# A change to a kernel

A Trainium2 kernel in raw Bass. Each change is traced through the code before it is run; then its result is given, and at the end why.

## The inputs

From the reference program:

~~~python
kernel_name = 'mk_gnn_preln_d1_gnn_r64_1d95f7'
_drawn_inputs = setup_inputs
def setup_inputs(seed: int=0):
    np.random.seed(seed)
    _w = jnp.asarray
    def _rec_inputs():
        import jax
        import jax.numpy as jnp
        _gk = jax.random.key(seed)
        x = -0.0009044 + 1 * jax.random.normal(jax.random.fold_in(_gk, 1), (100000, 32), jnp.float32)
        src = jax.random.randint(jax.random.fold_in(_gk, 2), (25000,), 0, 100000, jnp.int32)
        dst = jnp.minimum((100000 * jax.random.uniform(jax.random.fold_in(_gk, 3), (25000,)) ** 2.0).astype(jnp.int32), 99999)
        _o = jnp.argsort(dst, stable=True)
        src = src[_o]
        dst = dst[_o]
        edge_attr3_2x32 = -8.16379e-05 + 0.999858 * jax.random.normal(jax.random.fold_in(_gk, 12), (25000, 2, 32), jnp.float32)
        return (x, src, dst, edge_attr3_2x32)
    x, src, dst, edge_attr3_2x32 = _rec_inputs()
    def _L0_gnn_setup():
        import jax, jax.numpy as jnp
        import numpy as np
        N = 50000
        E = 25000
        H = 2
        F = 32
        IN = 32
        OUT = 32
        NEG_SLOPE = 0.2
        key = jax.random.key(seed)
        ks = jax.random.split(key, 11)
        s = 0.1
        return {'feat': jax.random.normal(ks[0], (N, IN), jnp.float32), 'r_feat': jax.random.normal(ks[1], (E, H, F), jnp.float32), 'src': jax.random.randint(ks[2], (E,), 0, N), 'dst': jax.random.randint(ks[3], (E,), 0, N), 'W1': jax.random.normal(ks[4], (IN, OUT), jnp.float32) * s, 'b1': jnp.zeros((OUT,), jnp.float32), 'W2s': jax.random.normal(ks[5], (IN, H * F), jnp.float32) * s, 'b2s': jnp.zeros((H * F,), jnp.float32), 'W2d': jax.random.normal(ks[6], (IN, H * F), jnp.float32) * s, 'b2d': jnp.zeros((H * F,), jnp.float32), 'attn': jax.random.normal(ks[7], (1, H, F), jnp.float32) * s}
    _L0_gnn_all = _L0_gnn_setup()
    _L0_gnn_in = {k: v for k, v in _L0_gnn_all.items() if k in ('W1', 'b1', 'W2s', 'b2s', 'W2d', 'b2d', 'attn')}
    del _L0_gnn_all
    return {'x': x, 'src': src, 'dst': dst, 'edge_attr3_2x32': edge_attr3_2x32, 'L0_gnn_W1': _L0_gnn_in['W1'], 'L0_gnn_b1': _L0_gnn_in['b1'], 'L0_gnn_W2s': _L0_gnn_in['W2s'], 'L0_gnn_b2s': _L0_gnn_in['b2s'], 'L0_gnn_W2d': _L0_gnn_in['W2d'], 'L0_gnn_b2d': _L0_gnn_in['b2d'], 'L0_gnn_attn': _L0_gnn_in['attn']}
def setup_inputs(seed=0):
    import zlib
    import numpy as np
    out = dict(_drawn_inputs(seed))
    spreads = {'L0_gnn_b1': (0.0, 0.1), 'L0_gnn_b2s': (0.0, 0.8), 'L0_gnn_b2d': (0.0, 0.8)}
    factors = {'edge_attr3_2x32': 8.0, 'L0_gnn_W2s': 8.0, 'L0_gnn_W2d': 8.0, 'L0_gnn_attn': 8.0}
    for name, (base, spread) in spreads.items():
        noise = np.random.default_rng([zlib.crc32(name.encode()), seed]).standard_normal(out[name].shape)
        drawn = base * np.exp(spread * noise) if base else spread * noise
        out[name] = jnp.asarray(drawn.astype(out[name].dtype))
    for name, factor in factors.items():
        out[name] = (out[name] * factor).astype(out[name].dtype)
    return out
~~~

## The kernel

This version passes the check below. Parts that the changes do not touch are left out, as marked.

~~~python
import concourse.bass as bass
from concourse import mybir
from contextlib import ExitStack
def gnn_kernel(nc, x, src, dst, edge_attr, W1, b1, W2s, b2s, W2d, b2d, attn, out):
    fp32, bf16, i32 = mybir.dt.float32, mybir.dt.bfloat16, mybir.dt.int32
    ALU, ACT, AX = mybir.AluOpType, mybir.ActivationFunctionType, mybir.AxisListType
    ds = bass.ds
    N, F = x.shape
    E, H, _ = edge_attr.shape
    HF = H * F
    P = 128
    G = P // F
    EPS, SLOPE = 1e-5, 0.2
    C = -(-E // P)
    LASTROW = E - (P - 1) * C
    CC = 28
    K = C // CC
    assert C == K * CC
    NOWHERE = 2 * N
    COLS = (16, 12)
    OFF = (0, 16)
    UNITS = tuple([(c, min(2 * G, n - c)) for c in range(0, n, 2 * G)] for n in COLS)
    UPC = sum(len(u) for u in UNITS)
    BIG = 1.5e38
    SP_ = 2500
    SN = E // SP_
    KEY = 1 << 15
    assert SN * SP_ == E and P * C < KEY
    PN = 125
    NN = N // PN
    PA = 112
    U = 4 * G
    MU = NN // U // K
    MU0 = NN // U - (K - 1) * MU
    MN, MN0 = MU * U, MU0 * U
    assert NN == MN0 + (K - 1) * MN and MU <= MU0 and N == PN * NN
    MS = 4
    x_n = x.rearrange("(p n) f -> p n f", p=PN)
    out_n = out.rearrange("(p n) f -> p n f", p=PN)
    BIAS_STEPS = 9
    WEIGHT_DMAS = 16 * (3 * G + 4 * 3 + 1)
    r_e = edge_attr.rearrange("e h f -> e (h f)")
    ctx = ExitStack()
    with ctx:
        def sb(name, shape, dt=fp32):
            return ctx.enter_context(nc.sbuf_tensor(name, shape, dt))
        def pb(name):
            return ctx.enter_context(nc.psum_tensor(name, [P, 512], fp32))
        def sem(name):
            return ctx.enter_context(nc.semaphore(name))
        ident = sb("ident", [P, P])
        w2s_blocks = sb("w2s_blocks", [P, G * HF])
        w2d_blocks = sb("w2d_blocks", [P, G * HF])
        w1_blocks = sb("w1_blocks", [P, G * F])
        ones = sb("ones", [P, P], bf16)
        BIAS = {"b2s": (0, G * HF), "b2sd": (G * HF, 2 * G * HF), "b1": (2 * G * HF, 2 * G * HF + G * F)}
        NB = 2 * G * HF + G * F
        PARTS = (0, 32, 64)
        bias = sb("bias", [P, NB])
        bias_rest = sb("bias_rest", [P, NB])
        b2d_row = sb("b2d_row", [P, G * HF])
        bias_parts = sb("bias_parts", [P, NB], bf16)
        bias_part = sb("bias_part", [P, 3, NB], bf16)
        attn_all = sb("attn_all", [P, HF])
        eps = sb("eps", [P, 1])
        src_idx = sb("src_idx", [P, C], i32)
        dst_ext = sb("dst_ext", [P, C + 2], i32)
        dst_f = sb("dst_f", [P, C + 2])
        idx_s = [sb(f"idx_s{b}", [P, COLS[b]], i32) for b in (0, 1)]
        idx_d = [sb(f"idx_d{b}", [P, COLS[b]], i32) for b in (0, 1)]
        cont = sb("cont", [P, C])
        cnext = sb("cnext", [P, C])
# ... lines 73 to 84 left out
        whole_row = sb("whole_row", [F, 2, P])
        reset_row = sb("reset_row", [F, 2, P])
# ... lines 87 to 89 left out
        er = sb("er", [P, C, HF])
# ... lines 91 to 139 left out
        def reuse(a, b, name="xcm"):
            at = taken[name]
            taken[name] += a * b
            return flat2({"xcm": xcm, "sqm": sqm}[name])[:, at:at + a * b].rearrange("p (a b) -> p a b", b=b)
# ... lines 144 to 162 left out
        ps_om = [pb(f"ps_om{j}") for j in (0, 1)]
        ps_row = pb("ps_row")
        src_sorted = nc.dram_tensor("src_sorted", [P * C, 1], i32, kind="Internal").ap()
        dst_sorted = nc.dram_tensor("dst_sorted", [P * C, 1], i32, kind="Internal").ap()
        attr_sorted = nc.dram_tensor("attr_sorted", [P * C, HF], fp32, kind="Internal").ap()
        s_zero = sem("s_zero")
        s_idx = sem("s_idx")
        s_w = sem("s_w")
        s_attr = sem("s_attr")
        s_ident = sem("s_ident")
        s_const = sem("s_const")
        s_load = [sem(f"s_load{h}") for h in (0, 1)]
        s_store = [sem(f"s_store{h}") for h in (0, 1)]
        s_flag0 = sem("s_flag0")
        s_downs = sem("s_downs")
        s_down = sem("s_down")
        s_flag = sem("s_flag")
        s_iota = sem("s_iota")
# ... lines 181 to 184 left out
        s_piece = sem("s_piece")
        s_place = sem("s_place")
        s_col = sem("s_col")
        s_colscat = sem("s_colscat")
        s_go = sem("s_go")
        s_reload = sem("s_reload")
        s_setup = sem("s_setup")
        s_bias = sem("s_bias")
        s_whole = sem("s_whole")
        s_ends = sem("s_ends")
        s_rowt = sem("s_rowt")
        s_ring = sem("s_ring")
        s_begun = sem("s_begun")
# ... lines 198 to 260 left out
        def chunks(engine, body):
            body(0)
            with engine.Fori(1, K) as k:
                body(k)
        def chunks_and_last(engine, body):
            body(0)
            with engine.Fori(1, K - 1) as k:
                body(k)
            body(K - 1)
        def later(k):
            return not isinstance(k, int) or k > 0
        def is_last(k):
            return isinstance(k, int) and k == K - 1
        batches = [(b, i, c, n) for b in (0, 1) for i, (c, n) in enumerate(UNITS[b])]
        unit_no = {(b, i): q for q, (b, i, _, _) in enumerate(batches)}
        THIRD = ((1, 0), (0, COLS[1]))
        assert UNITS[1][0] == UNITS[0][0]
        unit_no3 = {}
        for b, _ in THIRD:
            for i in range(len(UNITS[b])):
                unit_no3[b, i] = len(unit_no3)
        def unit_end3(k, b):
            return UPC * k + unit_no3[b, len(UNITS[b]) - 1] + 1
        def biased(which):
            c0, c1 = BIAS[which]
            return bias_parts[:, c0:c1]
        def unit_end(k, b):
            return UPC * k + unit_no[b, len(UNITS[b]) - 1] + 1
        block = ctx.enter_context(nc.Block())
        @block.sync
        def _(sp):
            sp.wait_ge(s_zero, 1)
            sp.dma_start(src_idx[0:P - 1, 0:C], src[0:(P - 1) * C].rearrange("(p c) -> p c", c=C)).then_inc(s_idx, 16)
            sp.dma_start(src_idx[P - 1:P, 0:LASTROW], src[(P - 1) * C:E].rearrange("(p c) -> p c", p=1)).then_inc(s_idx, 16)
            sp.dma_start(dst_ext[0:1, 1:C + 2], dst[0:C + 1].rearrange("(p c) -> p c", p=1)).then_inc(s_idx, 16)
            inner = bass.AP(tensor=dst.tensor, offset=dst.offset + C - 1, ap=[[C, P - 2], [1, C + 2]])
            sp.dma_start(dst_ext[1:P - 1, 0:C + 2], inner).then_inc(s_idx, 16)
            sp.dma_start(dst_ext[P - 1:P, 0:LASTROW + 1],
                         dst[(P - 1) * C - 1:E].rearrange("(p c) -> p c", p=1)).then_inc(s_idx, 16)
            def move(n0, u0, u1, out_of_x):
                for p0, p1 in ((0, PA), (PA, PN)):
                    here = xm[p0:p1, u0 * U:u1 * U, :]
                    if out_of_x:
                        sp.dma_start(here, x_n[p0:p1, ds(n0 + u0 * U, (u1 - u0) * U), :]).then_inc(s_load[u0 > 0], 16)
                    else:
                        sp.dma_start(out_n[p0:p1, ds(n0 + u0 * U, (u1 - u0) * U), :], here).then_inc(s_store[u0 > 0], 16)
            move(0, 0, MS, True)
            move(0, MS, MU0, True)
            sp.wait_ge(s_zero, 2)
            for p0, p1, c in ((0, PA, C), (PA, P - 1, C), (P - 1, P, LASTROW)):
                sp.dma_start(er[p0:p1, 0:c, :],
                             r_e[p0 * C:p0 * C + (p1 - p0 - 1) * C + c, :].rearrange("(p c) j -> p c j", c=c)
                             ).then_inc(s_attr, 16)
            def turn(m, n0, units, u_end, more=True):
                for h, (u0, u1) in enumerate(((0, MS), (MS, units))):
                    sp.wait_ge(s_done, u_end - units + u1)
                    move(n0, u0, u1, False)
                    if more:
                        sp.wait_ge(s_store[h], 32 * (m + 1))
                        move(n0 + units * U, u0, u1 if h == 0 else MU, True)
            turn(0, 0, MU0, MU0)
            with sp.Fori(1, K - 1) as m:
                turn(m, (m - 1) * MN + MN0, MU, m * MU + MU0)
            turn(K - 1, (K - 2) * MN + MN0, MU, (K - 1) * MU + MU0, more=False)
        @block.gpsimd
        def _(pool):
            nc.gpsimd.memset(ident[:], 0.0).then_inc(s_ident, 1)
            pool.wait_ge(s_ident, 1)
            nc.gpsimd.affine_select(out=ident[:], in_=ident[:], compare_op=ALU.not_equal, fill=1.0, base=0,
                                    pattern=[[-1, P]], channel_multiplier=1).then_inc(s_ident, 1)
            pool.wait_ge(s_flag, 1)
            flag = pool.value_load(unsorted[0:1, 0:1], min_val=0, max_val=1)
            with pool.If(flag != 0):
                nc.gpsimd.iota(iota_i, pattern=[[1, C]], base=0, channel_multiplier=C).then_inc(s_iota, 1)
                nc.gpsimd.iota(iota_o, pattern=[[1, SP_]], base=0, channel_multiplier=0).then_inc(s_iota, 1)
                with pool.Fori(0, SN) as j:
                    nc.gpsimd.dma_start(others, dst[ds(j * SP_, SP_)].rearrange("(a c) -> a c", a=1).to_broadcast([P, SP_])
                                        ).then_inc(s_others, 16)
                    pool.wait_ge(s_piece, j + 1)
                    pool.sem_inc(s_go, 1)
                with pool.Fori(0, C) as c:
                    pool.wait_ge(s_col, 4 * c + 4)
                    pool.sem_inc(s_go, 1)
                    for sorted_, col in ((src_sorted, col_src[:]), (dst_sorted, col_dst[:]), (attr_sorted, col_attr[:])):
                        nc.gpsimd.indirect_dma_start(sorted_, bass.IndirectOffsetOnAxis(ap=col_place[:], axis=0), col, None,
                                                     bounds_check=P * C - 1, oob_is_err=False).then_inc(s_colscat, 16)
                pool.wait_ge(s_colscat, 3 * 16 * C)
                rows_of = lambda v, w: v.rearrange("(p c) w -> p (c w)", p=P)
                nc.gpsimd.dma_start(src_idx[:, 0:C], rows_of(src_sorted, 1)).then_inc(s_reload, 16)
                nc.gpsimd.dma_start(flat2(er), rows_of(attr_sorted, HF)).then_inc(s_reload, 16)
                one = lambda a, b: dst_sorted[a:b, :].rearrange("(p c) w -> p (c w)", p=1)
                nc.gpsimd.dma_start(dst_ext[0:1, 1:C + 2], one(0, C + 1)).then_inc(s_reload, 16)
                nc.gpsimd.dma_start(dst_ext[P - 1:P, 0:C + 1], one((P - 1) * C - 1, P * C)).then_inc(s_reload, 16)
                nc.gpsimd.dma_start(dst_ext[1:P - 1, 0:C + 2],
                                    bass.AP(tensor=dst_sorted.tensor, offset=dst_sorted.offset + C - 1, ap=[[C, P - 2], [1, C + 2]])
                                    ).then_inc(s_reload, 16)
            def gather(k):
                for b in (0, 1):
                    pool.wait_ge(s_ring, 2 * k + b + 1)
                    if later(k):
                        pool.wait_ge(s_ecent, 2 * k + b - 1)
                        pool.wait_ge(s_kept, 2 * k + b - 1)
                    pool.sem_inc(s_begun, 1)
                    for j in range(COLS[b]):
                        for side, idx in ((0, idx_s[b]), (1, idx_d[b])):
                            nc.gpsimd.indirect_dma_start(
                                xe[b][:, side, j, :], None, x,
                                bass.IndirectOffsetOnAxis(ap=idx[:, j:j + 1], axis=0)).then_inc(s_gather[b], 16)
            chunks(pool, gather)
            for h in (0, 1):
                pool.wait_ge(s_store[h], 32 * K)
            def scatter(k):
                for place3, (b, _) in enumerate(THIRD):
                    pool.wait_ge(s_scidx, 2 * k + place3 + 1)
                    pool.wait_ge(s_row, unit_end3(k, b))
                    pool.sem_inc(s_begun, 1)
                    for j in range(COLS[b]):
                        nc.gpsimd.indirect_dma_start(
                            out, bass.IndirectOffsetOnAxis(ap=ring[b][:, j:j + 1], axis=0),
                            rows[b][:, j, :], None, bounds_check=N - 1, oob_is_err=False).then_inc(s_scat[b], 16)
            chunks(pool, scatter)
            pool.wait_ge(s_fixs, 1)
            nc.gpsimd.indirect_dma_start(
                out, bass.IndirectOffsetOnAxis(ap=fix_idx[:], axis=0), fix_rows[:], None,
                bounds_check=N - 1, oob_is_err=False).then_inc(s_fixed, 16)
            for b in (0, 1):
                pool.wait_ge(s_scat[b], 16 * COLS[b] * K)
            pool.wait_ge(s_fixed, 16)
        @block.scalar
        def _(act):
            act.wait_ge(s_const, 1)
            for c in range(G):
                for dest, w in ((w2s_blocks, W2s), (w2d_blocks, W2d), (w1_blocks, W1)):
                    m = w.shape[1]
                    act.dma_start(dest[c * F:(c + 1) * F, c * m:(c + 1) * m], w).then_inc(s_w, 16)
            for p in PARTS:
                for dest, c0, v in ((bias, BIAS["b2s"][0], b2s), (bias, BIAS["b2sd"][0], b2s), (bias, BIAS["b1"][0], b1),
                                    (b2d_row, 0, b2d)):
                    m = v.shape[0]
                    act.dma_start(dest[p:p + 1, c0:c0 + G * m].rearrange("p (c m) -> p c m", m=m),
                                  v.rearrange("(a c m) -> a c m", a=1, c=1).to_broadcast([1, G, m])).then_inc(s_w, 16)
            act.dma_start(attn_all[:], attn.rearrange("a h f -> a (h f)").to_broadcast([P, HF])).then_inc(s_w, 16)
            def node_square(units, t):
                act.wait_ge(s_mcent, t)
                nc.scalar.activation(sqm[0:PN, 0:units * U, :], xcm[0:PN, 0:units * U, :], ACT.Square).then_inc(s_msq, 1)
            def node_sqrt(units, t):
                act.wait_ge(s_mvar, t)
                nc.scalar.activation(stdm[0:PN, 0:units * U], varm[0:PN, 0:units * U], ACT.Sqrt, scale=1.0 / F,
                                     bias=eps[0:PN, :]).then_inc(s_mstd, 1)
            def node_relu(units, u0):
                for j in units:
                    act.wait_ge(s_tm, u0 + j + 1)
                    if not isinstance(u0, int) or u0 + j - 1 > 0:
                        act.wait_ge(s_om, u0 + j - (j > 0))
                    nc.scalar.activation(htm[j % 2][:], ps_tm[:, 0:4 * PN], ACT.Relu).then_inc(s_htm, 1)
            def edge_relu(k, b, i):
                c, n = UNITS[b][i]
                q = UPC * k + unit_no[b, i]
                act.wait_ge(s_te, q + 1)
                if later(k) or unit_no[b, i] > 1:
                    act.wait_ge(s_b, q - 1)
                nc.scalar.activation(hte[unit_no[b, i] % 2][:, 0:n * 2 * F], ps_te[:, 0:n * 2 * F], ACT.Relu).then_inc(s_hte, 1)
            def edge_small(k, b, i):
                c, n = UNITS[b][i]
                q = UPC * k + unit_no[b, i]
                act.wait_ge(s_s, q + 1)
                if later(k) or unit_no[b, i]:
                    act.wait_ge(s_leak, q)
                nc.scalar.activation(small_s[:, 0:n * HF], ps_s[:, 0:n * HF], ACT.Copy,
                                     scale=SLOPE).then_inc(s_small, 1)
# ... lines 431 to 433 left out
            def chunk(k):
                for b in (0, 1):
                    t = 2 * k + b + 1
                    act.wait_ge(s_gather[b], 16 * 2 * COLS[b] * (k + 1))
                    nc.scalar.activation(base[:, ds(k * CC + OFF[b], COLS[b]), :], xe[b][:, 1, :, :],
                                         ACT.Copy).then_inc(s_kept, 1)
# ... lines 440 to 456 left out
            chunks_and_last(act, chunk)
            act.wait_ge(s_less, 1)
            nc.scalar.activation(prob[:], prob[:], ACT.Exp).then_inc(s_exp, 1)
            def third(k):
                for place3, (b, off) in enumerate(THIRD):
                    t = 2 * k + place3 + 1
                    if later(k):
                        act.wait_ge(s_run, t - 2)
                    nc.scalar.activation(
                        cont_f[b][:, :, 1:COLS[b]],
                        cont[:, ds(k * CC + off + 1, COLS[b] - 1)].rearrange("p (a c) -> p a c", a=1).to_broadcast([P, F, COLS[b] - 1]),
                        ACT.Copy).then_inc(s_contf, 1)
                    act.wait_ge(s_z, t)
                    nc.scalar.activation(z[b], z[b], ACT.Exp).then_inc(s_ez, 1)
                    act.wait_ge(s_run, t)
                    nc.scalar.activation(run_t[b], run[b][:].rearrange("p f c -> p c f"), ACT.Copy).then_inc(s_runt, 1)
                    for i, (c, n) in enumerate(UNITS[b]):
                        q = UPC * k + unit_no3[b, i]
                        act.wait_ge(s_tu, q + 1)
                        if later(k) or unit_no3[b, i]:
                            act.wait_ge(s_ou, q)
                        nc.scalar.activation(ut[:, 0:n * F], ps_te[:, 0:n * F], ACT.Copy).then_inc(s_ut, 1)
            chunks(act, third)
        @block.tensor
        def _(pe):
            pe.wait_ge(s_downs, 1)
            nc.tensor.matmul(ps_row[0:1, 0:1], downs[:], ones_col[:], start=True, stop=True).then_inc(s_down, 1)
            pe.wait_ge(s_ident, 2)
            pe.wait_ge(s_w, WEIGHT_DMAS)
            pe.wait_ge(s_const, 2)
            pe.wait_ge(s_bias, BIAS_STEPS)
            def node_units(units, t, u0):
                pe.wait_ge(s_mnorm, t)
                def transposes(j):
                    if not isinstance(u0, int) or u0 + j > 0:
                        pe.wait_ge(s_htm, u0 + j)
                    for g in range(4):
                        a = j * U + g * G
                        m = nc.tensor.transpose(ps_tm[:, g * PN:(g + 1) * PN],
                                                xcm[0:PN, a:a + G, :].rearrange("p a f -> p (a f)"),
                                                ident[0:PN, 0:PN])
                    m.then_inc(s_tm, 1)
                transposes(0)
                for j in units:
                    if j + 1 < len(units):
                        transposes(j + 1)
                    if not isinstance(u0, int) or u0 + j > 1:
                        pe.wait_ge(s_done, u0 + j - 1)
                    pe.wait_ge(s_htm, u0 + j + 1)
                    for g in range(4):
                        o = ps_om[j % 2][0:PN, g * P:(g + 1) * P]
                        nc.tensor.matmul(o, ones[:, 0:PN], biased("b1"), start=True, stop=False)
                        m = nc.tensor.matmul(o, htm[j % 2][:, g * PN:(g + 1) * PN], w1_blocks[:], start=False, stop=True)
                    m.then_inc(s_om, 1)
            pe.wait_ge(s_whole, 2)
            for w in (0, 1):
                m = nc.tensor.transpose(ps_row[0:F, w * P:(w + 1) * P], whole[:, w, :], ident[:])
            m.then_inc(s_rowt, 1)
            node_units(range(MU0), 1, 0)
            def edge_transposes(k, b, i):
                c, n = UNITS[b][i]
                q = UPC * k + unit_no[b, i]
                if later(k) or unit_no[b, i]:
                    pe.wait_ge(s_hte, q)
                for g in range(n // G):
                    for side in (0, 1):
                        m = nc.tensor.transpose(ps_te[:, (2 * g + side) * P:(2 * g + side + 1) * P],
                                                xce[b][:, side, c + g * G:c + (g + 1) * G, :].rearrange("p c f -> p (c f)"), ident[:])
                m.then_inc(s_te, 1)
            def chunk(k):
                for b in (0, 1):
                    pe.wait_ge(s_enorm, 2 * k + b + 1)
                    edge_transposes(k, b, 0)
                    for i, (c, n) in enumerate(UNITS[b]):
                        q = UPC * k + unit_no[b, i]
                        again = later(k) or unit_no[b, i]
                        if i + 1 < len(UNITS[b]):
                            edge_transposes(k, b, i + 1)
                        pe.wait_ge(s_hte, q + 1)
                        if again:
                            pe.wait_ge(s_leak, q)
                        ht = hte[unit_no[b, i] % 2]
                        hs = [ht[:, 2 * g * P:(2 * g + 1) * P] for g in range(n // G)]
                        hd = [ht[:, (2 * g + 1) * P:(2 * g + 2) * P] for g in range(n // G)]
                        def products(ps, m, which, factors):
                            for g in range(n // G):
                                o = ps[:, g * G * m:(g + 1) * G * m]
                                nc.tensor.matmul(o, ones[:], biased(which), start=True, stop=False)
                                for f, (rows_t, w) in enumerate(factors):
                                    last_mm = nc.tensor.matmul(o, rows_t[g], w[:], start=False, stop=f == len(factors) - 1)
                            return last_mm
                        products(ps_s, HF, "b2sd", ((hs, w2s_blocks), (hd, w2d_blocks))).then_inc(s_s, 1)
                        if again:
                            pe.wait_ge(s_er, q)
# ... lines 551 to 557 left out
            for r, (left, right) in enumerate(((left_max, right_max), (left_sum, right_sum))):
# ... lines 559 to 563 left out
                nc.tensor.transpose(ps_s[:, 0:H], left[0:H, 0:P], ident[0:H, 0:H])
                pe.wait_ge(s_ends, 6 * r + 6)
                nc.tensor.transpose(ps_s[:, H:2 * H], right[0:H, 1:P + 1], ident[0:H, 0:H]).then_inc(s_rowt, 1)
            def third(k):
                for place3, (b, _) in enumerate(THIRD):
                    pe.wait_ge(s_runt, 2 * k + place3 + 1)
                    for i, (c, n) in enumerate(UNITS[b]):
                        q = UPC * k + unit_no3[b, i]
                        again = later(k) or unit_no3[b, i]
                        if again:
                            pe.wait_ge(s_ut, q)
                        for g in range(n // G):
                            m = nc.tensor.transpose(ps_te[:, g * P:(g + 1) * P],
                                                    run_t[b][:, c + g * G:c + (g + 1) * G, :].rearrange("p c f -> p (c f)"),
                                                    ident[:])
                        m.then_inc(s_tu, 1)
                        pe.wait_ge(s_ut, q + 1)
                        if again:
                            pe.wait_ge(s_row, q)
                        for g in range(n // G):
                            m = nc.tensor.matmul(ps_b[:, g * G * F:(g + 1) * G * F], ut[:, g * P:(g + 1) * P],
                                                 w1_blocks[:], start=True, stop=True)
                        m.then_inc(s_ou, 1)
            chunks(pe, third)
            nc.tensor.transpose(ps_row[0:F, 0:P], run[0][:, :, COLS[0] - 1], ident[:]).then_inc(s_fixt, 1)
            pe.wait_ge(s_fix, 1)
            nc.tensor.transpose(ps_row[:, P:P + F], left_sum[:, 0:P], ident[0:F, 0:F]).then_inc(s_fixt, 1)
            pe.wait_ge(s_fix, 2)
            nc.tensor.transpose(ps_row[0:F, 2 * P:3 * P], fix_in[:], ident[:]).then_inc(s_fixt, 1)
            pe.wait_ge(s_fix, 3)
            nc.tensor.matmul(ps_row[:, 3 * P:3 * P + F], fix_t[:], w1_blocks[0:F, 0:F], start=True, stop=True).then_inc(s_fixt, 1)
        @block.vector
        def _(dve):
            V = nc.vector
            V.memset(src_idx[:], 0)
            V.memset(dst_ext[:], NOWHERE).then_inc(s_zero, 1)
            V.memset(ones_col[:], 1.0)
            V.memset(bias[:], 0.0)
            V.memset(b2d_row[:], 0.0)
            V.memset(bias_parts[:], 0.0)
            V.memset(w2s_blocks[:], 0.0)
            V.memset(w2d_blocks[:], 0.0)
            V.memset(w1_blocks[:], 0.0).then_inc(s_const, 1)
            V.memset(er[96:P, LASTROW:C, :], 0.0).then_inc(s_zero, 1)
            V.memset(eps[:], EPS)
            for b in (0, 1):
                V.memset(cont_f[b][:, :, 0:1], 0.0)
            V.memset(closed_sum[:], 0.0)
            V.memset(left_max[:, 0:1], -BIG)
            V.memset(left_sum[:, 0:1], 0.0)
            V.memset(right_max[:, P:P + 1], -BIG)
            V.memset(right_sum[:, P:P + 1], 0.0)
            V.memset(ones[:], 1.0).then_inc(s_const, 1)
            def indices(k, b):
                c = k * CC + OFF[b]
                V.tensor_copy(idx_s[b][:], src_idx[:, ds(c, COLS[b])])
                V.tensor_scalar(idx_d[b][:], dst_ext[:, ds(c + 1, COLS[b])], float(N - 1), None, ALU.min).then_inc(s_ring, 1)
            dve.wait_ge(s_idx, 16 * 5)
            V.tensor_tensor(down[:], dst_ext[:, 1:C + 1], dst_ext[:, 2:C + 2], ALU.is_gt).then_inc(s_flag0, 1)
            dve.wait_ge(s_flag0, 1)
            V.reduce_sum(downs[:], down[:], AX.X).then_inc(s_downs, 1)
            dve.wait_ge(s_down, 1)
            V.tensor_scalar(unsorted[:], ps_row[0:1, 0:1], 1.0, None, ALU.min).then_inc(s_flag, 1)
            dve.wait_ge(s_flag, 1)
            flag = dve.value_load(unsorted[0:1, 0:1], min_val=0, max_val=1)
            with dve.If(flag != 0):
                dve.wait_ge(s_attr, 48)
                dve.wait_ge(s_iota, 2)
# ... lines 632 to 640 left out
                with V.Fori(0, SN) as j:
                    dve.wait_ge(s_others, 16 * j + 16)
                    V.tensor_scalar(others_key, others, float(KEY), None, ALU.mult).then_inc(s_prep, 1)
                    with V.Fori(0, C) as c:
                        dve.wait_ge(s_prep, len(prep) + 1 + 2 * j)
                        V.scalar_tensor_tensor(differ, others_key, own_key[:, ds(c, 1)], others_no,
                                               ALU.subtract, ALU.add).then_inc(s_differ, 1)
                        dve.wait_ge(s_differ, j * C + c + 1)
                        V.tensor_scalar(differ, differ, own_no[:, ds(c, 1)], None, ALU.is_lt, ALU.add,
                                        accum_out=smaller[:, ds(c, 1)]).then_inc(s_count, 1)
                        dve.wait_ge(s_count, j * C + c + 1)
                    V.tensor_tensor(place, place, smaller, ALU.add).then_inc(s_prep, 1)
                    dve.wait_ge(s_prep, len(prep) + 2 + 2 * j)
                    V.tensor_scalar(own_no, own_no, -float(SP_), None, ALU.add).then_inc(s_piece, 1)
                    dve.wait_ge(s_piece, j + 1)
                V.tensor_copy(place_i, place).then_inc(s_place, 1)
                dve.wait_ge(s_place, 1)
                with V.Fori(0, C) as c:
                    for to, of in ((col_place, place_i), (col_src, src_idx), (col_dst, dst_ext[:, 1:])):
                        V.tensor_copy(to[:], of[:, ds(c, 1)]).then_inc(s_col, 1)
                    V.tensor_copy(col_attr[:], er[:, ds(c, 1), :].rearrange("p a j -> p (a j)")).then_inc(s_col, 1)
                    dve.wait_ge(s_colscat, 48 * c + 48)
                dve.wait_ge(s_reload, 16 * 5)
            for b in (0, 1):
                indices(0, b)
            count = [0]
            def step(ins):
                count[0] += 1
                ins.then_inc(s_setup, 1)
                dve.wait_ge(s_setup, count[0])
            step(V.tensor_copy(dst_f[:], dst_ext[:, 0:C + 2]))
# ... lines 672 to 679 left out
            step(V.tensor_tensor_scan(tail[:, ::-1], cnext[:, ::-1], cnext[:, ::-1], 1.0, ALU.mult, ALU.mult))
            V.tensor_copy(whole[:, 0, :], head[:, C - 1:C].to_broadcast([P, F])).then_inc(s_whole, 1)
            V.tensor_copy(whole[:, 1, :], tail[:, 0:1].to_broadcast([P, F])).then_inc(s_whole, 1)
            step(V.tensor_scalar(reset[:], cont[:], -1.0, BIG, ALU.add, ALU.mult))
            step(V.tensor_scalar(reset_next[:], cnext[:], -1.0, BIG, ALU.add, ALU.mult))
# ... lines 685 to 693 left out
            def over(v, p, n):
                return v[0:p, 0:n].rearrange("p (a b) -> p a b", b=1).to_broadcast([p, n, F])
            def node_norm(units, t):
                n = units * U
                a, ac, sq = xm[0:PN, 0:n, :], xcm[0:PN, 0:n, :], sqm[0:PN, 0:n, :]
                for h in (0, 1):
                    dve.wait_ge(s_load[h], 32 * t)
                V.reduce_sum(summ[0:PN, 0:n], a, AX.X).then_inc(s_msum, 1)
                yield
                dve.wait_ge(s_msum, t)
                V.scalar_tensor_tensor(ac, over(summ, PN, n), -1.0 / F, a, ALU.mult, ALU.add).then_inc(s_mcent, 1)
                yield
                dve.wait_ge(s_msq, t)
                V.reduce_sum(varm[0:PN, 0:n], sq, AX.X).then_inc(s_mvar, 1)
                yield
                dve.wait_ge(s_mstd, t)
                V.reciprocal(rstdm[0:PN, 0:n], stdm[0:PN, 0:n]).then_inc(s_mrstd, 1)
                dve.wait_ge(s_mrstd, t)
                V.tensor_tensor(ac, ac, over(rstdm, PN, n), ALU.mult).then_inc(s_mnorm, 1)
                yield
            def node_add(j, u0):
                o = xm[0:PN, j * U:(j + 1) * U, :].rearrange("p a f -> p (a f)")
                dve.wait_ge(s_om, u0 + j + 1)
                V.tensor_tensor(o, ps_om[j % 2][0:PN, :], o, ALU.add).then_inc(s_done, 1)
            dve.wait_ge(s_w, WEIGHT_DMAS)
            steps = [0]
            def split(ins):
                steps[0] += 1
                ins.then_inc(s_bias, 1)
                dve.wait_ge(s_bias, steps[0])
            c0, c1 = BIAS["b2sd"]
            split(V.tensor_tensor(bias[:, c0:c1], bias[:, c0:c1], b2d_row[:], ALU.add))
            for i, of in ((0, bias), (1, bias_rest), (2, bias_rest)):
                split(V.tensor_copy(bias_part[:, i, :], of[:]))
                if i < 2:
                    split(V.tensor_tensor(bias_rest[:], of[:], bias_part[:, i, :], ALU.subtract))
            for i, p in enumerate(PARTS):
                split(V.tensor_copy(bias_parts[p:p + 1, :], bias_part[p:p + 1, i, :]))
            assert steps[0] == BIAS_STEPS
            dve.wait_ge(s_rowt, 1)
            step(V.tensor_copy(whole_row[:].rearrange("f w p -> f (w p)"), ps_row[0:F, 0:2 * P]))
            step(V.tensor_scalar(reset_row[:], whole_row[:], -1.0, BIG, ALU.add, ALU.mult))
            for _ in node_norm(MU0, 1):
                pass
            for j in range(MU0):
                node_add(j, 0)
            dve.wait_ge(s_attr, 48)
            def edge_norm(k, b):
                t, n = 2 * k + b + 1, COLS[b]
                a = xe[b][:].rearrange("p s c f -> p (s c) f")
                ac = xce[b][:].rearrange("p s c f -> p (s c) f")
                sq = sqe[b][:].rearrange("p s c f -> p (s c) f")
                dve.wait_ge(s_gather[b], 16 * 2 * n * (k + 1))
                if not is_last(k):
                    indices(k + 1, b)
                V.reduce_sum(sume[:, 0:2 * n], a, AX.X).then_inc(s_esum, 1)
                dve.wait_ge(s_esum, t)
                V.scalar_tensor_tensor(ac, over(sume, P, 2 * n), -1.0 / F, a, ALU.mult, ALU.add).then_inc(s_ecent, 1)
                yield
                dve.wait_ge(s_esq, t)
                V.reduce_sum(vare[:, 0:2 * n], sq, AX.X).then_inc(s_evar, 1)
# ... lines 755 to 757 left out
                dve.wait_ge(s_erstd, t)
                V.tensor_tensor(ac, ac, over(rstde, P, 2 * n), ALU.mult).then_inc(s_enorm, 1)
                yield
            def edge_unit(k, b, i):
# ... lines 762 to 769 left out
                V.tensor_tensor(flat(er[:, cols, :]), ps_en[:, 0:m * HF], flat(er[:, cols, :]),
                                ALU.mult).then_inc(s_er, 1)
                dve.wait_ge(s_b, q + 1)
                dve.wait_ge(s_kept, 2 * k + b + 1)
                V.tensor_tensor(flat(base[:, cols, :]), ps_b[:, 0:m * F], flat(base[:, cols, :]), ALU.add).then_inc(s_base, 1)
            def edge_score(k, b):
                t, n = 2 * k + b + 1, COLS[b]
# ... lines 777 to 779 left out
                V.tensor_tensor(leak[b][:], leak[b][:], attn_all[:].rearrange("p (a j) -> p a j", a=1).to_broadcast([P, n, HF]),
                                ALU.mult).then_inc(s_watt, 1)
                V.reduce_max(mxe[:, 0:H * n], rr, AX.X).then_inc(s_mx, 1)
                dve.wait_ge(s_watt, t)
# ... lines 784 to 790 left out
                def node_steps(n):
                    for _ in range(n if nodes else 0):
                        next(nodes)
                def node_adds(units):
                    for j in units if nodes else ():
                        node_add(j, u0)
# ... lines 797 to 905 left out
_INS = ["x", "src", "dst", "edge_attr3_2x32", "L0_gnn_W1", "L0_gnn_b1", "L0_gnn_W2s", "L0_gnn_b2s",
        "L0_gnn_W2d", "L0_gnn_b2d", "L0_gnn_attn"]
def kernel(**inputs):
# ... lines 909 to 914 left out
    for name in _INS:
        a = _np.ascontiguousarray(inputs[name])
        arrays[f"in_{name}_dram"] = a
        args.append(nc.dram_tensor(f"in_{name}_dram", a.shape, _mybir.dt.from_np(a.dtype), kind="ExternalInput").ap())
    shape = inputs["x"].shape
    out = nc.dram_tensor("out_0_dram", shape, _mybir.dt.float32, kind="ExternalOutput").ap()
# ... lines 921 to 924 left out
~~~

## The check

Each version is built for the chip and then run in the instruction-level simulator with its race detector on. The run must end, and the outputs must be finite and agree with the reference within bounds. A version can fail by a data race, a semaphore race, a deadlock, NaN or inf, wrong values, a read of memory that it has not written, or a refusal by the build. The simulator fills memory that was never written with NaN and refuses most reads of bytes that still belong to an earlier tile. The race detector takes semaphore waits and drains, with what follows from them, as order. Queue order serves between TensorE's matmuls and transposes, except in the row-tile case below; on another engine it does not order a compute instruction's write after an earlier compute instruction's read, whatever the distance. It also counts as data races, when nothing orders them, two engines on one PSUM bank and 32-partition quadrant, reads included; two matmuls from different row tiles of one tiling mode into one bank and quadrant; and two Pool instructions in which different Q7 cores both read or both write the same 16 partitions, the cores being counted from each operand's start partition. A wait on an engine's compute instruction covers its earlier compute instructions. Most reads of SBUF or PSUM bytes last written under another tensor's name are refused, padding included.

## Change 1, to the kernel above

~~~diff
--- before.py
+++ after.py
@@ -38,7 +38,7 @@
     x_n = x.rearrange("(p n) f -> p n f", p=PN)
     out_n = out.rearrange("(p n) f -> p n f", p=PN)
     BIAS_STEPS = 9
-    WEIGHT_DMAS = 16 * (3 * G + 4 * 3 + 1)
+    WEIGHT_DMAS = 16 * 7
     r_e = edge_attr.rearrange("e h f -> e (h f)")
     ctx = ExitStack()
     with ctx:
@@ -52,6 +52,7 @@
         w2s_blocks = sb("w2s_blocks", [P, G * HF])
         w2d_blocks = sb("w2d_blocks", [P, G * HF])
         w1_blocks = sb("w1_blocks", [P, G * F])
+        w_all = [sb(f"w_all{i}", [P, w.shape[1]]) for i, w in enumerate((W2s, W2d, W1))]
         ones = sb("ones", [P, P], bf16)
         BIAS = {"b2s": (0, G * HF), "b2sd": (G * HF, 2 * G * HF), "b1": (2 * G * HF, 2 * G * HF + G * F)}
         NB = 2 * G * HF + G * F
@@ -63,6 +64,7 @@
         bias_part = sb("bias_part", [P, 3, NB], bf16)
         attn_all = sb("attn_all", [P, HF])
         eps = sb("eps", [P, 1])
+        zeros = sb("zeros", [P, HF])
         src_idx = sb("src_idx", [P, C], i32)
         dst_ext = sb("dst_ext", [P, C + 2], i32)
         dst_f = sb("dst_f", [P, C + 2])
@@ -166,11 +168,13 @@
         dst_sorted = nc.dram_tensor("dst_sorted", [P * C, 1], i32, kind="Internal").ap()
         attr_sorted = nc.dram_tensor("attr_sorted", [P * C, HF], fp32, kind="Internal").ap()
         s_zero = sem("s_zero")
+        s_pads = sem("s_pads")
         s_idx = sem("s_idx")
         s_w = sem("s_w")
         s_attr = sem("s_attr")
         s_ident = sem("s_ident")
         s_const = sem("s_const")
+        s_blocks = sem("s_blocks")
         s_load = [sem(f"s_load{h}") for h in (0, 1)]
         s_store = [sem(f"s_store{h}") for h in (0, 1)]
         s_flag0 = sem("s_flag0")
@@ -188,6 +192,7 @@
         s_colscat = sem("s_colscat")
         s_go = sem("s_go")
         s_reload = sem("s_reload")
+        s_again = sem("s_again")
         s_setup = sem("s_setup")
         s_bias = sem("s_bias")
         s_whole = sem("s_whole")
@@ -290,8 +295,6 @@
         @block.sync
         def _(sp):
             sp.wait_ge(s_zero, 1)
-            sp.dma_start(src_idx[0:P - 1, 0:C], src[0:(P - 1) * C].rearrange("(p c) -> p c", c=C)).then_inc(s_idx, 16)
-            sp.dma_start(src_idx[P - 1:P, 0:LASTROW], src[(P - 1) * C:E].rearrange("(p c) -> p c", p=1)).then_inc(s_idx, 16)
             sp.dma_start(dst_ext[0:1, 1:C + 2], dst[0:C + 1].rearrange("(p c) -> p c", p=1)).then_inc(s_idx, 16)
             inner = bass.AP(tensor=dst.tensor, offset=dst.offset + C - 1, ap=[[C, P - 2], [1, C + 2]])
             sp.dma_start(dst_ext[1:P - 1, 0:C + 2], inner).then_inc(s_idx, 16)
@@ -306,7 +309,7 @@
                         sp.dma_start(out_n[p0:p1, ds(n0 + u0 * U, (u1 - u0) * U), :], here).then_inc(s_store[u0 > 0], 16)
             move(0, 0, MS, True)
             move(0, MS, MU0, True)
-            sp.wait_ge(s_zero, 2)
+            sp.wait_ge(s_pads, 1)
             for p0, p1, c in ((0, PA, C), (PA, P - 1, C), (P - 1, P, LASTROW)):
                 sp.dma_start(er[p0:p1, 0:c, :],
                              r_e[p0 * C:p0 * C + (p1 - p0 - 1) * C + c, :].rearrange("(p c) j -> p c j", c=c)
@@ -354,6 +357,7 @@
                 nc.gpsimd.dma_start(dst_ext[1:P - 1, 0:C + 2],
                                     bass.AP(tensor=dst_sorted.tensor, offset=dst_sorted.offset + C - 1, ap=[[C, P - 2], [1, C + 2]])
                                     ).then_inc(s_reload, 16)
+                pool.wait_ge(s_again, 2)
             def gather(k):
                 for b in (0, 1):
                     pool.wait_ge(s_ring, 2 * k + b + 1)
@@ -388,18 +392,27 @@
             pool.wait_ge(s_fixed, 16)
         @block.scalar
         def _(act):
+            act.wait_ge(s_zero, 1)
+            act.dma_start(src_idx[0:P - 1, 0:C], src[0:(P - 1) * C].rearrange("(p c) -> p c", c=C)).then_inc(s_idx, 16)
+            act.dma_start(src_idx[P - 1:P, 0:LASTROW], src[(P - 1) * C:E].rearrange("(p c) -> p c", p=1)).then_inc(s_idx, 16)
+            act.wait_ge(s_zero, 2)
+            nc.scalar.activation(er[96:P, LASTROW:C, :], zeros[96:P, :].rearrange("p (a j) -> p a j", a=1
+                                                                                ).to_broadcast([P - 96, C - LASTROW, HF]),
+                                 ACT.Copy).then_inc(s_pads, 1)
+            for dest, w in zip(w_all, (W2s, W2d, W1)):
+                act.dma_start(dest[:], bass.AP(tensor=w.tensor, offset=w.offset, ap=[[0, G], [w.shape[1], F], [1, w.shape[1]]])
+                              ).then_inc(s_w, 16)
+            for dest, v in ((bias[:, 0:G * HF], b2s), (b2d_row[:], b2d), (bias[:, 2 * G * HF:NB], b1)):
+                m = v.shape[0]
+                act.dma_start(dest, bass.AP(tensor=v.tensor, offset=v.offset, ap=[[0, P], [0, G], [1, m]])).then_inc(s_w, 16)
+            act.dma_start(attn_all[:], attn.rearrange("a h f -> a (h f)").to_broadcast([P, HF])).then_inc(s_w, 16)
             act.wait_ge(s_const, 1)
-            for c in range(G):
-                for dest, w in ((w2s_blocks, W2s), (w2d_blocks, W2d), (w1_blocks, W1)):
-                    m = w.shape[1]
-                    act.dma_start(dest[c * F:(c + 1) * F, c * m:(c + 1) * m], w).then_inc(s_w, 16)
-            for p in PARTS:
-                for dest, c0, v in ((bias, BIAS["b2s"][0], b2s), (bias, BIAS["b2sd"][0], b2s), (bias, BIAS["b1"][0], b1),
-                                    (b2d_row, 0, b2d)):
-                    m = v.shape[0]
-                    act.dma_start(dest[p:p + 1, c0:c0 + G * m].rearrange("p (c m) -> p c m", m=m),
-                                  v.rearrange("(a c m) -> a c m", a=1, c=1).to_broadcast([1, G, m])).then_inc(s_w, 16)
-            act.dma_start(attn_all[:], attn.rearrange("a h f -> a (h f)").to_broadcast([P, HF])).then_inc(s_w, 16)
+            act.wait_ge(s_w, WEIGHT_DMAS)
+            for dest, w in zip((w2s_blocks, w2d_blocks, w1_blocks), w_all):
+                m = w.shape[1]
+                for c in range(G):
+                    nc.scalar.activation(dest[c * F:(c + 1) * F, c * m:(c + 1) * m], w[c * F:(c + 1) * F, :], ACT.Copy
+                                         ).then_inc(s_blocks, 1)
             def node_square(units, t):
                 act.wait_ge(s_mcent, t)
                 nc.scalar.activation(sqm[0:PN, 0:units * U, :], xcm[0:PN, 0:units * U, :], ACT.Square).then_inc(s_msq, 1)
@@ -482,7 +495,7 @@
             pe.wait_ge(s_downs, 1)
             nc.tensor.matmul(ps_row[0:1, 0:1], downs[:], ones_col[:], start=True, stop=True).then_inc(s_down, 1)
             pe.wait_ge(s_ident, 2)
-            pe.wait_ge(s_w, WEIGHT_DMAS)
+            pe.wait_ge(s_blocks, 3 * G)
             pe.wait_ge(s_const, 2)
             pe.wait_ge(s_bias, BIAS_STEPS)
             def node_units(units, t, u0):
@@ -595,17 +608,16 @@
         @block.vector
         def _(dve):
             V = nc.vector
-            V.memset(src_idx[:], 0)
-            V.memset(dst_ext[:], NOWHERE).then_inc(s_zero, 1)
+            V.memset(src_idx[96:P, LASTROW:C], 0)
+            V.memset(dst_ext[0:1, 0:1], NOWHERE)
+            V.memset(dst_ext[96:P, LASTROW:C + 2], NOWHERE).then_inc(s_zero, 1)
+            V.memset(zeros[:], 0.0).then_inc(s_zero, 1)
             V.memset(ones_col[:], 1.0)
-            V.memset(bias[:], 0.0)
-            V.memset(b2d_row[:], 0.0)
-            V.memset(bias_parts[:], 0.0)
+            V.memset(eps[:], EPS)
             V.memset(w2s_blocks[:], 0.0)
             V.memset(w2d_blocks[:], 0.0)
             V.memset(w1_blocks[:], 0.0).then_inc(s_const, 1)
-            V.memset(er[96:P, LASTROW:C, :], 0.0).then_inc(s_zero, 1)
-            V.memset(eps[:], EPS)
+            V.memset(bias_parts[:], 0.0)
             for b in (0, 1):
                 V.memset(cont_f[b][:, :, 0:1], 0.0)
             V.memset(closed_sum[:], 0.0)
@@ -617,11 +629,13 @@
             def indices(k, b):
                 c = k * CC + OFF[b]
                 V.tensor_copy(idx_s[b][:], src_idx[:, ds(c, COLS[b])])
-                V.tensor_scalar(idx_d[b][:], dst_ext[:, ds(c + 1, COLS[b])], float(N - 1), None, ALU.min).then_inc(s_ring, 1)
+                return V.tensor_scalar(idx_d[b][:], dst_ext[:, ds(c + 1, COLS[b])], float(N - 1), None, ALU.min)
             dve.wait_ge(s_idx, 16 * 5)
             V.tensor_tensor(down[:], dst_ext[:, 1:C + 1], dst_ext[:, 2:C + 2], ALU.is_gt).then_inc(s_flag0, 1)
             dve.wait_ge(s_flag0, 1)
             V.reduce_sum(downs[:], down[:], AX.X).then_inc(s_downs, 1)
+            for b in (0, 1):
+                indices(0, b).then_inc(s_ring, 1)
             dve.wait_ge(s_down, 1)
             V.tensor_scalar(unsorted[:], ps_row[0:1, 0:1], 1.0, None, ALU.min).then_inc(s_flag, 1)
             dve.wait_ge(s_flag, 1)
@@ -661,8 +675,8 @@
                     V.tensor_copy(col_attr[:], er[:, ds(c, 1), :].rearrange("p a j -> p (a j)")).then_inc(s_col, 1)
                     dve.wait_ge(s_colscat, 48 * c + 48)
                 dve.wait_ge(s_reload, 16 * 5)
-            for b in (0, 1):
-                indices(0, b)
+                for b in (0, 1):
+                    indices(0, b).then_inc(s_again, 1)
             count = [0]
             def step(ins):
                 count[0] += 1
@@ -715,14 +729,20 @@
                 o = xm[0:PN, j * U:(j + 1) * U, :].rearrange("p a f -> p (a f)")
                 dve.wait_ge(s_om, u0 + j + 1)
                 V.tensor_tensor(o, ps_om[j % 2][0:PN, :], o, ALU.add).then_inc(s_done, 1)
-            dve.wait_ge(s_w, WEIGHT_DMAS)
             steps = [0]
             def split(ins):
                 steps[0] += 1
                 ins.then_inc(s_bias, 1)
                 dve.wait_ge(s_bias, steps[0])
+            dve.wait_ge(s_rowt, 1)
+            step(V.tensor_copy(whole_row[:].rearrange("f w p -> f (w p)"), ps_row[0:F, 0:2 * P]))
+            step(V.tensor_scalar(reset_row[:], whole_row[:], -1.0, BIG, ALU.add, ALU.mult))
+            nodes = node_norm(MU0, 1)
+            next(nodes)
+            next(nodes)
+            dve.wait_ge(s_w, WEIGHT_DMAS)
             c0, c1 = BIAS["b2sd"]
-            split(V.tensor_tensor(bias[:, c0:c1], bias[:, c0:c1], b2d_row[:], ALU.add))
+            split(V.tensor_tensor(bias[:, c0:c1], bias[:, 0:c0], b2d_row[:], ALU.add))
             for i, of in ((0, bias), (1, bias_rest), (2, bias_rest)):
                 split(V.tensor_copy(bias_part[:, i, :], of[:]))
                 if i < 2:
@@ -730,10 +750,7 @@
             for i, p in enumerate(PARTS):
                 split(V.tensor_copy(bias_parts[p:p + 1, :], bias_part[p:p + 1, i, :]))
             assert steps[0] == BIAS_STEPS
-            dve.wait_ge(s_rowt, 1)
-            step(V.tensor_copy(whole_row[:].rearrange("f w p -> f (w p)"), ps_row[0:F, 0:2 * P]))
-            step(V.tensor_scalar(reset_row[:], whole_row[:], -1.0, BIG, ALU.add, ALU.mult))
-            for _ in node_norm(MU0, 1):
+            for _ in nodes:
                 pass
             for j in range(MU0):
                 node_add(j, 0)
@@ -745,7 +762,7 @@
                 sq = sqe[b][:].rearrange("p s c f -> p (s c) f")
                 dve.wait_ge(s_gather[b], 16 * 2 * n * (k + 1))
                 if not is_last(k):
-                    indices(k + 1, b)
+                    indices(k + 1, b).then_inc(s_ring, 1)
                 V.reduce_sum(sume[:, 0:2 * n], a, AX.X).then_inc(s_esum, 1)
                 dve.wait_ge(s_esum, t)
                 V.scalar_tensor_tensor(ac, over(sume, P, 2 * n), -1.0 / F, a, ALU.mult, ALU.add).then_inc(s_ecent, 1)
~~~

### Trace

1. The hunks in order, facts only.
- `WEIGHT_DMAS` goes from 16 * 25 = 400 to 16 * 7 = 112.
- New SBUF tensors: `w_all0..2` of [128, 64], [128, 64], [128, 32], and `zeros` of [128, 64]. New semaphores: `s_pads`, `s_blocks`, `s_again`.
- Sync: the two `src_idx` loads leave, and the wait before the `er` loads becomes `s_pads` 1.
- Pool: `pool.wait_ge(s_again, 2)` ends the unsorted branch.
- Scalar: the two `src_idx` loads arrive, with an `er` padding copy, three `w_all` loads, three bias loads, the attn load and twelve block copies on `s_blocks`.
- Tensor: the `s_w` wait becomes `s_blocks` 3 * G = 12.
- Vector: narrower memsets of `src_idx` and `dst_ext`; the `bias`, `b2d_row` and `er` memsets leave; `eps` and `bias_parts` memsets move. `indices(0, b)` moves before the flag, with a repeat inside the If.
- Vector: the `s_rowt` wait, the two `whole_row` steps and two `next(nodes)` move ahead of the `s_w` wait and the splits. The first split reads `bias[:, 0:c0]`.
- `edge_norm` puts the `s_ring` increment on the returned instruction.

2. Sizes: E = 25000, P = 128, C = 196, LASTROW = 25000 - 127 * 196 = 108, K = 7, G = 4, HF = 64. SBUF grows by 4 * (64 + 64 + 32 + 64) = 896 bytes per partition. The total cannot be formed from the printed lines.

3. Is `src_idx` fully written? The loads fill rows 0..126, columns 0..195, and row 127, columns 0..107. `V.memset(src_idx[96:P, LASTROW:C], 0)` supplies row 127, columns 108..195. The memset on the `dst_ext` tail raises `s_zero` to 1 and covers the earlier memsets, and ACT waits `s_zero` 1 before its overlapping load. Closed.

4. Is `dst_ext` fully written? Row 0 gets column 0 from a memset and 1..197 by DMA. Rows 1..126 get 0..197. Row 127 gets 0..108 by DMA and 109..197 from the memset of 108..197. Sync waits `s_zero` 1 before these loads. Closed.

5. `s_idx` now collects 3 * 16 from SP and 2 * 16 from ACT. The only printed wait is `dve.wait_ge(s_idx, 16 * 5)`, the sum of all five. By the Trainium skill's DMA page only the full increment means landed data, and 80 is reachable only with all five complete. No partial count can satisfy it.

6. `er` padding: ACT waits `s_zero` 2, which comes after the `zeros` memset. It reads `zeros[96:P, :]` as [32, 1, 64] broadcast to [32, 88, 64], and writes `er[96:P, 108:196, :]` of the same shape. SP waits `s_pads` 1 before its `er` loads. DVE waits `s_attr` 48 before using `er`, which follows from those loads. Ordered.

7. Weights: seven DMAs raise `s_w` to 112. `w_all` holds the F rows of each weight G times over, since the source walks `[[0, G], [m, F], [1, m]]`, so partition 32c + f holds row f. ACT waits `s_const` 1 (blocks zeroed) and `s_w` 112, then copies `w[c * F:(c + 1) * F, :]` into the diagonal block at starts 0, 32, 64, 96. Twelve increments meet PE's wait of 12.
Source and destination of these loads have different dimension counts ([4, 32, m] against [128, m]; [128, 4, m] against [128, 4m]) but equal element counts. Whether the builder takes this is not shown, so a small risk of refusal stays open.

8. Bias: NB = 640. The loads fill `bias` columns 0..255 and 512..639. The first split fills 256..511 from columns 0..255 plus `b2d_row`, giving b2s + b2d as before. Both sources are fully written behind `s_w` 112, so removing their memsets leaves no hole. The `bias_parts` memset precedes waited DVE instructions, for instance the `s_flag0` wait, so the later row copies are ordered after it.

9. The early `indices(0, b)`: each call ends with an `s_ring` increment, giving 1 and 2, which is what `gather(0)` waits for. Since `dst` is sorted by the inputs, the flag is 0 and the If is skipped. Were it taken, Pool would wait `s_again` 2, and DVE gives two such increments after `s_reload` 80. For k = 1, the increments 3 and 4 come from `edge_norm`. The counts agree.

10. The moved `s_rowt` wait: who raises `s_rowt` first, and what stands before that instruction? PE runs in this order:
 - `pe.wait_ge(s_downs, 1)`, then the flag matmul with `s_down`;
 - `pe.wait_ge(s_ident, 2)`, `pe.wait_ge(s_blocks, 3 * G)`, `pe.wait_ge(s_const, 2)`;
 - `pe.wait_ge(s_bias, BIAS_STEPS)`, that is 9;
 - `pe.wait_ge(s_whole, 2)`, then the two transposes of `whole` and `m.then_inc(s_rowt, 1)`.
So `s_rowt` reaches 1 only after `s_bias` has reached 9.

11. DVE in the new order: after the `s_whole` increments and setup steps it meets `dve.wait_ge(s_rowt, 1)`. The nine `split(...)` calls, which carry `ins.then_inc(s_bias, 1)`, stand after that wait. They count 1 (b2sd) + 3 copies + 2 subtractions + 3 row copies = 9, and `assert steps[0] == BIAS_STEPS` agrees. At the `s_rowt` wait, `s_bias` has had none of these increments.

12. Could another instruction free either side? The other printed `s_rowt` increment is the PE transpose in the left/right loop, much later on the same PE queue. The printed `s_bias` increment is only the one in `split`. The transposes that raise `s_rowt` sit behind PE's sequencer wait, so they are not issued while it blocks. In the old order the splits came first and `s_rowt` second, which matched PE; the PE hunk changes only the `s_w` line and leaves the `s_bias` wait where it was. The cycle is DVE waits `s_rowt` 1, PE waits `s_bias` 9, `s_bias` needs DVE. It holds on every schedule.

13. Remaining engines: ACT enters `node_square` and waits `s_mcent` 1, which comes from the second `next(nodes)`, also behind the blocked DVE wait. SP's `turn` waits `s_done`, also from DVE. Pool can issue the first gathers, then stops at `s_ring` 3. Nobody releases the pair.

14. Do the two `next(nodes)` add a cycle of their own? They need `s_load` 32 each from SP's first `move` calls, which depend only on `s_zero` 1. They would pass if reached.

15. Ranking: the certain fault is the PE/DVE cycle on `s_rowt` and `s_bias`, met in the setup before any node result. The accesses made before it (steps 3 to 7 and 9) are ordered and written. The mixed-dimension DMA patterns are only a possible refusal by the build. The forecast is that the version stops in a deadlock.

Verdict before the run: it deadlocks (chance of passing: 2 in 100).

### Result

The version deadlocked.

~~~text
DeadlockException: Deadlock detected!
simulate(): machine quiescent with 12 timeline(s) still parked — deadlock:
  Core 0: PE waits for DVE, DVE waits for PE.
  The program has branches, so an instruction said to be still to come may never run.
  Core 0: PE is stuck at I-1164 (EventSemaphore, just before kernel.py:526): s_bias (Sem129) is 0 and must be >= 9. DVE I-2106 (TensorTensor, kernel.py:745) would add 1, but comes 5 instructions after I-2096, where DVE is stuck; 8 more instructions would add to it.
  Core 0: DVE is stuck at I-2096 (TensorCopy, kernel.py:738): s_rowt (Sem132) is 0 and must be >= 1. PE I-1166 (Matmult, kernel.py:526) would add 1, but comes 2 instructions after I-1164, where PE is stuck; 6 more instructions would add to it.
  Core 0: ACT is stuck at I-823 (Activation, kernel.py:418): s_mcent (Sem159) is 0 and must be >= 1. DVE I-2104 (T
~~~

## Trying a fix

Steps 10 to 12 found it: PE at `s_bias` 0 of 9, DVE at `s_rowt` 0 of 1; ACT's stop at `s_mcent` follows, where the message is cut. The `whole` transposes need no bias, so PE's bias wait belongs after them, before `node_units`, keeping DVE's order.

~~~diff
--- before.py
+++ after.py
@@ -498,5 +498,4 @@
             pe.wait_ge(s_blocks, 3 * G)
             pe.wait_ge(s_const, 2)
-            pe.wait_ge(s_bias, BIAS_STEPS)
             def node_units(units, t, u0):
                 pe.wait_ge(s_mnorm, t)
@@ -526,4 +525,5 @@
                 m = nc.tensor.transpose(ps_row[0:F, w * P:(w + 1) * P], whole[:, w, :], ident[:])
             m.then_inc(s_rowt, 1)
+            pe.wait_ge(s_bias, BIAS_STEPS)
             node_units(range(MU0), 1, 0)
             def edge_transposes(k, b, i):
~~~

PE now needs only `s_ident`, `s_blocks`, `s_const` and `s_whole` before it raises `s_rowt`, and none of these waits on the splits. DVE then passes, centres the nodes and raises `s_bias` to 9 before `s_mnorm`. The first reader of `bias_parts` still stands behind the moved wait. The remaining risk is a fault in left-out lines or in the bias and padding loads that the early stop hid; a pass is likely. Chance of passing: 87 in 100.

The patched version passed the check.

The run confirms the cause and the patch in the simulator with these sorted inputs; the patched version was not run on a chip. It cures the fault: the wait moves past two transposes that need no bias, and no part of the change is given up. The forecast's "PE now needs only" leaves out `pe.wait_ge(s_downs, 1)`, which DVE satisfies before its splits. The unsorted branch was not taken.

## Why change 1 failed

The deciding rule comes from the code and the message: an engine passes no wait before its count is reached, and nothing queued behind that wait is issued meanwhile. Before the change DVE ran its splits ahead of its `s_rowt` wait, which matched PE's order. A chip would hang too (not run); the debugging page of the Trainium skill lists unsatisfiable semaphore waits as a cause of hangs.

The trace in hindsight. The forecast was right, by the cause the message reports. Steps 10 to 12 decided it and hold. Step 13's wait of ACT on `s_mcent` 1 is confirmed.

The doubt in step 7 about loads whose two sides have different dimension counts is settled: the program was built and simulated, and the patched version keeps those loads. The total SBUF use in step 2 rested on left-out lines and fitted.

To carry over. When a change moves a wait ahead of a block of increments on one engine, list for the engine that satisfies it every wait standing before its increment, and check that none needs the block just postponed.
